# A change to a kernel

A Trainium2 kernel in Tile for eight cores. Each change is traced through the code before it is run; then its result is given, and at the end why.

## The inputs

From the reference program:

~~~python
kernel_name = 'mk_cond_resid_d4_seqx_r4_f61d52'
~~~

The reference program's inputs, by name, type and shape, before any split over the cores:

~~~text
x: bfloat16 [8, 256, 512]
cond_2048: bfloat16 [8, 512]
L0_cond_Wq: bfloat16 [256, 256]
L0_cond_Wk: bfloat16 [256, 256]
L0_cond_Wv: bfloat16 [256, 256]
L0_cond_b: bfloat16 [1]
L1_cond_W_emb: bfloat16 [512, 1024]
L1_cond_b_emb: bfloat16 [1024]
L1_cond_g_norm: bfloat16 [512]
L1_cond_W_qkv: bfloat16 [512, 1536]
L1_cond_g_q: bfloat16 [32]
L1_cond_g_k: bfloat16 [32]
L1_cond_W_out: bfloat16 [512, 512]
L2_cond_W_ih: bfloat16 [512, 1536]
L2_cond_W_hh: bfloat16 [512, 1536]
L2_cond_b_ih: bfloat16 [1536]
L2_cond_b_hh: bfloat16 [1536]
L3_cond_rms_weight: bfloat16 [512]
L3_cond_Wk: bfloat16 [512, 512]
L3_cond_Wo: bfloat16 [512, 512]
L3_cond_ln_gamma: bfloat16 [512]
L3_cond_ln_beta: bfloat16 [512]
~~~

## The kernel

This version passes the check below. Lines that stand in the diff are not repeated here, as marked.

~~~python
from contextlib import ExitStack
import concourse.bass as bass
import concourse.tile as tile
from concourse import mybir
from concourse.masks import make_identity
from concourse.replica_groups import get_cc_xor_peer_info
F32 = mybir.dt.float32
BF = mybir.dt.bfloat16
AF = mybir.ActivationFunctionType
OP = mybir.AluOpType
AX = mybir.AxisListType
P = 128
NEG = -1e30
SWEEPS = 6
ENG = mybir.EngineType
def input_shard_spec():
    return {"x": (("core_a", "core_b", "hbm"), None, None)}
def kernel(tc, ins, outs):
    nc = tc.nc
    PSUM = bass.MemoryType.PSUM
    pid = nc.sync.partition_id()
    NOSYNC = mybir.DependencyInfo(mybir.DependencyClass.NoSync, mybir.DependencyReason.DATA)
    def mm(out, lhsT, rhs, start, stop):
        return nc.tensor.matmul(out, lhsT, rhs, start=start, stop=stop, skip_group_check=True)
    with ExitStack() as ctx:
# ... lines 26 to 51 stand in the diff
            t = wp.tile([P, n], BF, name=name)
            nc.scalar.dma_start(out=t[:], in_=key.rearrange("(k p) -> p k", p=P))
            return t
        def wide(name, key, n, eng):
            t = wp.tile([P, 4, n], BF, name=name)
            eng.dma_start(out=t[:], in_=ins[key][:].rearrange("(k p) n -> p k n", p=P))
            return t
        ident = wp.tile([P, P], BF, name="ident")
        make_identity(nc, ident[:])
        b_emb = col("b_emb", 8, ins["L1_cond_b_emb"][:])
        g_norm = col("g_norm", 4, ins["L1_cond_g_norm"][:])
# ... lines 63 to 72 stand in the diff
        bias_full = wp.tile([P, 2048], BF, name="bias_full")
        nc.gpsimd.memset(bias_full[:], 0.0)
        bi_row = wp.tile([1, 1024], BF, name="bi_row")
        nc.sync.dma_start(out=bi_row[:], in_=ins["L2_cond_b_ih"][0:1024].unsqueeze(0))
        nc.sync.dma_start(out=bias_full[0:1, 0:1536], in_=ins["L2_cond_b_hh"][:].unsqueeze(0))
        nc.sync.dma_start(out=bias_full[0:1, 1536:2048], in_=ins["L2_cond_b_ih"][1024:1536].unsqueeze(0))
        W_ih = wide("W_ih", "L2_cond_W_ih", 1536, nc.sync)
        W_hh = wide("W_hh", "L2_cond_W_hh", 1536, nc.sync)
        qcol = wp.tile([P, 4], BF, name="qcol")
        nc.sync.dma_start(out=qcol[:], in_=cond[1, :].rearrange("(k p) -> p k", p=P))
        rmsw = wp.tile([P, 4], BF, name="rmsw")
        nc.sync.dma_start(out=rmsw[:], in_=ins["L3_cond_rms_weight"][:].rearrange("(k p) -> p k", p=P))
        gam = wp.tile([P, 512], BF, name="gam")
        nc.sync.dma_start(out=gam[:], in_=ins["L3_cond_ln_gamma"][:].unsqueeze(0).to_broadcast([P, 512]))
# ... lines 87 to 104 stand in the diff
        nc.gpsimd.memset(Va[:, :, :, 16:17], 1.0)
        ones_bf = wp.tile([P, P], BF, name="ones_bf")
        nc.gpsimd.memset(ones_bf[:], 1.0)
        ones_f = wp.tile([P, P], F32, name="ones_f")
        nc.gpsimd.memset(ones_f[:], 1.0)
        blk = wp.tile([P, 4], BF, name="blk")
        nc.gpsimd.memset(blk[:], 0.0)
        for j in range(4):
            nc.gpsimd.memset(blk[32 * j:32 * j + 32, j:j + 1], 1.0)
        sel = wp.tile([P, 8, 32], BF, name="sel")
        selg = wp.tile([P, 8, 32], BF, name="selg")
        nc.gpsimd.memset(sel[:], 0.0)
        nc.gpsimd.memset(selg[:], 0.0)
        for m in range(8):
            nc.gpsimd.tensor_scalar_mul(sel[:, m, 4 * m:4 * m + 4], blk[:], 1.0 / 32)
        selT = wp.tile([32, 8, P], BF, name="selT")
        sWr = wp.tile([P, 1536], BF, name="sWr")
        nc.gpsimd.memset(sWr[:], 0.0)
        Va1 = ap.tile([P, 2, 16, 33], BF, name="Va1")
        nc.gpsimd.memset(Va1[:, :, :, 32:33], 1.0)
        every = [ap.tile([P, 7, 512], BF, name="every%d" % a) for a in range(2)]
        for a in range(2):
            nc.gpsimd.memset(every[a][:], 0.0)
        outb = [ap.tile([P, 512], BF, name="outb%d" % a) for a in range(2)]
        rcs = ap.tile([P, 8, 8], F32, name="rcs")
        rcs1 = ap.tile([P, 4, 8], F32, name="rcs1")
        zt = [ap.tile([P, 4, 129], F32, name="zt%d" % c) for c in range(2)]
        ct = [ap.tile([P, 4, 129], BF, name="ct%d" % c) for c in range(2)]
        for c in range(2):
# ... lines 134 to 154 stand in the diff
            for ct in range(2):
                for ot in range(2):
                    nc.tensor.transpose(tp[:, (ct * 2 + ot) * 128:(ct * 2 + ot + 1) * 128],
                                        wn[nm][:, ot, ct * 128:(ct + 1) * 128], ident[:])
# ... lines 159 to 175 stand in the diff
            for ct in range(2):
                mm(ps[:, 0:256], x_nat[:, ct, tt * 128:(tt + 1) * 128], WvT[:, ct, :], ct == 0, ct == 1)
            nc.vector.tensor_copy(Va[:, tt, :, 0:16], ps[:, 0:256].rearrange("p (h d) -> p h d", d=16))
        def xtrans():
            tp = bank(BF, 1024, "tp")
            for tt in range(4):
                for ct in range(2):
                    nc.tensor.transpose(tp[:, (tt * 2 + ct) * 128:(tt * 2 + ct + 1) * 128],
                                        x_nat[:, ct, tt * 128:(tt + 1) * 128], ident[:])
            nc.vector.tensor_copy(xT[:].rearrange("p a c -> p (a c)"), tp[:])
        x1T = ap.tile([P, 4, 256], BF, name="x1T")
        sq = ap.tile([P, 4, 256], BF, name="sq")
        pts0 = {}
        def scores(n):
            p, kt = divmod(n, 4)
            if kt == 0:
                pts0[p] = sp.tile([P, 4, 2, 512], BF, tag="pt", name="pt", bufs=2)
            g = p // 2
            s = bank2("s")
            for i in range(2):
                j = 2 * (p % 2) + i
# ... lines 197 to 211 stand in the diff
            yn = sp.tile([P, 4, 2, 16], BF, tag="yn", name="yn")
            nc.vector.tensor_tensor(yn[:].rearrange("p q h d -> p (q h) d"), yv[:, :, :, 0:16].rearrange("p q h d -> p (q h) d"),
                                    rcs[:, p, :].unsqueeze(2).to_broadcast([P, 8, 16]), OP.mult)
            c = slice(32 * p, 32 * p + 32)
            nc.vector.tensor_tensor(x1T[:, :, c], xT[:, :, c], yn[:].rearrange("p q h d -> p q (h d)"), OP.add)
            nc.vector.tensor_tensor(sq[:, :, c], x1T[:, :, c], x1T[:, :, c], OP.mult)
        qk_sb = [ap.tile([P, 2, 4, 128], BF, name="qk_sb%d" % h) for h in range(2)]
        qkn = ap.tile([P, 8, 256], BF, name="qkn")
        lnt = [ap.tile([P, 129], F32, name="lnt%d" % h) for h in range(2)]
        irs = [ap.tile([P, 128], BF, name="irs%d" % h) for h in range(2)]
        ei = [ap.tile([1, 128], BF, name="ei%d" % h) for h in range(2)]
        rcol = [ap.tile([P, 1], F32, name="rcol%d" % h) for h in range(2)]
        eps_row = wp.tile([1, 32], BF, name="eps_row")
        nc.gpsimd.memset(eps_row[:], 1e-6)
        hold = {}
        def half(hf):
            return slice(128 * hf, 128 * hf + 128)
        def f_ms(hf):
            c = half(hf)
            ms = hold["ms"] = bank(name="ms")
            for tt in range(4):
                mm(ms[:, 0:128], ones_bf[:], sq[:, tt, c], tt == 0, tt == 3)
            for tt in range(4):
                mm(ms[:, 128:129], sq[:, tt, c], ones_bf[:, 0:1], tt == 0, tt == 3)
        def f_irs(hf):
            nc.scalar.activation(lnt[hf][:], hold["ms"][:, 0:129], AF.Ln, scale=1.0 / 512, bias=eps6[:])
# ... lines 238 to 247 stand in the diff
            pv = hold["qk%d" % t]
            if t == 0:
                hold["q2"] = sp.tile([P, 2, 4, 128], BF, tag="q2", name="q2", bufs=1)
            q2 = hold["q2"]
            for m in range(4):
                mm(pv[:, m, :], sWr[:, (4 * t + m) * 128:(4 * t + m + 1) * 128], irs[hf][:], False, m == 3)
            nc.vector.tensor_copy(qk_sb[hf][:, t, :, :], pv)
            if hf:
                nc.scalar.activation(q2[:, t, :, :], pv, AF.Square)
            else:
                nc.vector.tensor_tensor(q2[:, t, :, :], qk_sb[hf][:, t, :, :], qk_sb[hf][:, t, :, :], OP.mult)
        def f_v(hf):
            ps = bank(name="v1")
            for k in range(4):
                mm(ps[:], x1T[:, k, half(hf)], W_qkv[:, k, 1024:1536], k == 0, False)
            mm(ps[:], irs[hf][:], sWr[:, 1024:1536], False, True)
            nc.vector.tensor_scalar(Va1[:, hf, :, 0:32], ps[:].rearrange("p (h d) -> p h d", d=32), rcol[hf][:], None, OP.mult)
        def f_ms2(hf):
            ms2 = hold["ms2"] = bank(name="ms2")
            for m in range(8):
                mm(ms2[0:32, 0:128], sel[:, m, :], hold["q2"][:, m // 4, m % 4, :], m == 0, False)
            mm(ms2[0:32, 0:128], eps_row[:], ei[hf][:], False, True)
        def f_rst(hf):
            ln2 = sp.tile([32, 128], F32, tag="ln2", name="ln2", bufs=1)
            rst = hold["rst"] = sp.tile([32, 128], BF, tag="rst", name="rst", bufs=1)
            nc.scalar.activation(ln2[:], hold["ms2"][0:32, 0:128], AF.Ln)
            nc.scalar.activation(rst[:], ln2[:], AF.Exp, scale=-0.5)
        def f_bc(hf):
            for t in (1, 0):
                ps = bank(name="bc")
                for m in range(4):
                    mm(ps[:, m * 128:(m + 1) * 128], selT[:, 4 * t + m, :], hold["rst"][:], True, True)
                nc.vector.tensor_tensor(qkn[:, 4 * t:4 * t + 4, half(hf)], qk_sb[hf][:, t, :, :],
                                        ps[:].rearrange("p (m c) -> p m c", m=4), OP.mult)
        ss = wp.tile([P, 8], F32, name="ss_sb")
        gs = wp.tile([P, 4], F32, name="gs")
        sh_bf = wp.tile([P, 4], BF, name="sh_bf")
        def mod_ss():
            sps = bank(name="ss")
            for m in range(8):
                for k in range(4):
                    mm(sps[:, m:m + 1], W_emb[:, k, m * 128:(m + 1) * 128], cond_col[:, k:k + 1], k == 0, k == 3)
# ... lines 290 to 299 stand in the diff
                nc.vector.tensor_scalar(w, w, gs[:, k:k + 1], None, OP.mult)
        def small_prep():
            gqk = wp.tile([P, 1], F32, name="gqk")
            nc.gpsimd.tensor_tensor(gqk[:], gq[:], gk[:], OP.mult)
            for m in range(8):
                if m < 4:
                    nc.gpsimd.tensor_scalar(selg[:, m, 4 * m:4 * m + 4], blk[:], gqk[:], float(32 ** -0.5), OP.mult, OP.mult)
                else:
                    nc.gpsimd.tensor_copy(selg[:, m, 4 * m:4 * m + 4], blk[:])
        def small_tr():
            tpb = bank(BF, 1024, "tp")
            for m in range(8):
                nc.tensor.transpose(tpb[0:32, m * 128:(m + 1) * 128], selg[:, m, :], ident[:])
            nc.vector.tensor_copy(selT[:].rearrange("c m p -> c (m p)"), tpb[0:32, :])
        wq3 = wp.tile([P, 4], F32, name="wq3")
        def late_prep():
            nc.gpsimd.tensor_tensor(bias_full[0:1, 0:1024], bias_full[0:1, 0:1024], bi_row[:], OP.add)
            nc.gpsimd.tensor_tensor(wq3[:], qcol[:], rmsw[:], OP.mult)
            for k in range(4):
                nc.gpsimd.tensor_tensor(W_out[:, k, k * 128:(k + 1) * 128], W_out[:, k, k * 128:(k + 1) * 128], ident[:], OP.add)
        WkT = wp.tile([P, 4, 512], BF, name="WkT")
        WoT = wp.tile([P, 4, 512], BF, name="WoT")
        def w3trans(src, dst, h2):
            tp = bank(BF, 1024, "tp")
            for hh in range(2):
                for kt in range(4):
# ... lines 326 to 353 stand in the diff
        ptk = [sp.tile([P, 16, 256], BF, tag="pt", name="ptk%d" % k, bufs=2) for k in range(2)]
        def s1(kt, j0, gs1, q0, q1):
            s = bank2("s1")
            w = q1 - q0
            for x, g in enumerate(gs1):
                for i in range(2):
                    j = 32 * (j0 + i)
                    mm(s[:, i, x * w:(x + 1) * w], qkn[j:j + 32, 4 + g, kt * 128:(kt + 1) * 128],
                       qkn[j:j + 32, g, q0:q1], True, True)
            v = ptk[kt][:].rearrange("p (g j) q -> p j g q", j=4)
# ... lines 364 to 383 stand in the diff
            ov = o[:, 0:264].rearrange("p (q h d) -> p q h d", q=2, h=4)
            for h in range(4):
                for qt in range(2):
                    for kt in range(2):
                        mm(ov[:, qt, h, :], ptk[kt][:, 4 * g + h, qt * 128:(qt + 1) * 128], Va1[:, kt, 4 * g + h, :], kt == 0, kt == 1)
            rc = rcs1[:, g, :]
            nc.vector.reciprocal(rc.rearrange("p (q h) -> p q h", q=2).unsqueeze(3), ov[:, :, :, 32:33])
            on = sp.tile([P, 2, 4, 32], BF, tag="on", name="on")
            nc.vector.tensor_tensor(on[:].rearrange("p q h d -> p (q h) d"), ov[:, :, :, 0:32].rearrange("p q h d -> p (q h) d"),
                                    rc.unsqueeze(2).to_broadcast([P, 8, 32]), OP.mult)
            hold["on%d" % g] = on
        def av1b(g, wo):
            on = hold["on%d" % g]
            tp = bank(BF, 1024, "otp")
            for qt in range(2):
                nc.tensor.transpose(tp[:, qt * 128:(qt + 1) * 128], on[:, qt, :, :].rearrange("p h d -> p (h d)"), ident[:])
            nc.vector.tensor_copy(oT[:, g, :], tp[:, 0:256])
        def av1c(g, wo):
            for m in range(4):
                mm(wo[m // 2][:, (m % 2) * 256:(m % 2 + 1) * 256], W_out[:, g, m * 128:(m + 1) * 128], oT[:, g, :],
# ... lines 404 to 447 stand in the diff
                        mm(T[c][:, u, :], W_ih[:, k, off + u * 128:off + (u + 1) * 128], x2T[:, k, c * CL:(c + 1) * CL], False, k == 3)
        def gh(sw, c):
            rhs = Hb[0][:, c, :, 0:CL] if sw == 1 else Dl[c]
            for T, off, ks in ((R, 0, (0, 1)), (N, 1024, (0, 1)), (R, 0, (2, 3)), (N, 1024, (2, 3)), (Z, 512, (0, 1, 2, 3))):
                for k in ks:
                    for u in range(4):
                        mm(T[c][:, u, :], W_hh[:, k, off + u * 128:off + (u + 1) * 128], rhs[:, k, :], False, True)
        def scan(sw, c, pr):
            H = Hb[sw % 2]
            u = slice(2 * pr, 2 * pr + 2)
            nc.vector.tensor_tensor_scan(H[:, c, u, :].rearrange("p u t -> p (u t)"), zt[c][:, u, :].rearrange("p u t -> p (u t)"),
                                         ct[c][:, u, :].rearrange("p u t -> p (u t)"), 0.0, OP.mult, OP.add)
            if c == 0:
                nc.gpsimd.tensor_copy(ct[1][:, u, 0:1], H[:, 0, u, CL:CL + 1])
        def delta(sw, c, pr):
            if 0 < sw < SWEEPS:
                u = slice(2 * pr, 2 * pr + 2)
                nc.vector.tensor_tensor(Dl[c][:, u, :], Hb[sw % 2][:, c, u, 0:CL], Hb[(sw + 1) % 2][:, c, u, 0:CL], OP.subtract)
        last = None
        for sw in range(SWEEPS + 1):
            for c in range(2):
                if sw == 0:
                    gi(c)
                else:
                    gh(sw, c)
                r = sp.tile([P, 4, CL], BF, tag="r", name="r")
                nc.scalar.activation(r[:], R[c], AF.Sigmoid)
                if sw == 0:
                    nc.scalar.copy(i_n[c][:], I[c])
                t = sp.tile([P, 4, CL], BF, tag="t", name="t")
                nc.vector.tensor_tensor(t[:], N[c], r[:], OP.mult)
                if last:
                    delta(*last, 0)
                t2 = sp.tile([P, 4, CL], BF, tag="t2", name="t2")
                nc.vector.tensor_tensor(t2[:], t[:], i_n[c][:], OP.add)
                if last:
                    scan(*last, 1)
                    delta(*last, 1)
                zc = sp.tile([P, 4, CL], BF, tag="zc", name="zc")
                nc.scalar.activation(zc[:], Z[c], AF.Sigmoid, scale=-1.0)
                n = sp.tile([P, 4, CL], BF, tag="n", name="n")
                nc.scalar.activation(n[:], t2[:], AF.Tanh)
                nc.scalar.activation(zt[c][:, :, 1:], Z[c], AF.Sigmoid)
                nc.vector.tensor_tensor(ct[c][:, :, 1:], zc[:], n[:], OP.mult)
                scan(sw, c, 0)
# ... lines 493 to 515 stand in the diff
            b = slice(4 * a, 4 * a + 4)
            nc.vector.tensor_tensor(brb[:, :, b], br[:, :, b], brx[:, :, b], OP.add)
        def l3_keys(a):
            for m in range(4):
                for k in range(4):
                    mm(kp[a][:, m * 4:(m + 1) * 4], WkT[:, k, m * 128:(m + 1) * 128], brb[:, k, 4 * a:4 * a + 4], k == 0, k == 3)
            kv = kp[a][:, 0:16].rearrange("p (m n) -> p m n", m=4)
# ... lines 523 to 528 stand in the diff
            for k in range(4):
                mm(Y[a][:, k * 128:(k + 1) * 128], x3T[:, k, half(a)], ident[:], k == 0, False)
        l3_sum(0, slice(0, 4))
        l3_brb(0)
        nc.gpsimd.tensor_tensor(x3T[:, :, half(0)], x2T[:, :, half(0)], H[:, 0, :, 1:], OP.add)
        l3_keys(0)
        scan(SWEEPS, 1, 1)
        l3_sum(1, slice(0, 2))
        l3_sum(1, slice(2, 4))
        l3_red(0)
        l3_y(0)
# ... lines 540 to 546 stand in the diff
        l3_y(1)
        l3 = ap.tile([P, 8], F32, name="l3")
        r3 = ap.tile([P, 8], F32, name="r3")
        nc.scalar.activation(l3[:], red[:, 0, :], AF.Ln, scale=1.0 / 512, bias=eps6[:])
        nc.scalar.activation(r3[:], l3[:], AF.Exp, scale=-0.5)
        PB = ap.tile([8, 512], BF, name="PB")
        nc.scalar.copy(PB[:], pb[0:8, :])
        s3 = ap.tile([P, 8], F32, name="s3")
        nc.vector.tensor_tensor(s3[:], red[:, 1, :], r3[:], OP.mult)
        mx = ap.tile([P, 1], F32, name="mx")
        nc.vector.tensor_reduce(mx[:], s3[:], axis=AX.X, op=OP.max, negate=True)
        e3 = ap.tile([P, 8], F32, name="e3")
        es = ap.tile([P, 1], F32, name="es")
        nc.scalar.activation(e3[:], s3[:], AF.Exp, bias=mx[:], accum_out=es[:])
        nc.vector.tensor_tensor(x3b[0][:], Y[0][:], bet[:], OP.add)
        e8 = ap.tile([8, 1], F32, name="e8")
        ed = ap.tile([8, 8], F32, name="ed")
        nc.vector.tensor_tensor(ed[:], e3[0:8, :], ident[0:8, 0:8], OP.mult)
        ri = ap.tile([8, 1], F32, name="ri")
        nc.vector.reciprocal(ri[:], es[0:8, :])
        nc.vector.tensor_reduce(e8[:], ed[:], axis=AX.X, op=OP.add)
        e8b = ap.tile([8, P], BF, name="e8b")
        nc.vector.tensor_scalar(e8b[:], ones_bf[0:8, :], e8[:], ri[:], OP.mult, OP.mult)
        mv = ap.tile([P, 2, 2], F32, name="mv")
        lv = ap.tile([P, 2], F32, name="lv")
        rv = ap.tile([P, 2], F32, name="rv")
        nc.vector.tensor_tensor(x3b[1][:], Y[1][:], bet[:], OP.add)
        for a in range(2):
            mm(Y[a][:], e8b[:], PB[:], False, True)
        u = [sp.tile([P, 512], BF, tag="u", name="u") for a in range(2)]
        for a in range(2):
            bs = ap.tile([P, 6], F32, name="bs%d" % a)
            nc.vector.bn_stats(bs[:], Y[a][:])
            nc.vector.bn_aggr(mv[:, a, :], bs[:])
            nc.scalar.activation(lv[:, a:a + 1], mv[:, a, 1:2], AF.Ln, bias=eps6[:])
            nc.scalar.activation(rv[:, a:a + 1], lv[:, a:a + 1], AF.Exp, scale=-0.5)
            nc.vector.scalar_tensor_tensor(u[a][:], Y[a][:], mv[:, a, 0:1], gam[:], OP.subtract, OP.mult)
            nc.vector.scalar_tensor_tensor(outb[a][:], u[a][:], rv[:, a:a + 1], x3b[a][:], OP.mult, OP.add)
        with tc.collective(replica_groups=[list(range(8))], shared_outs=[every[0][:], every[1][:]], sems=2) as cc:
            cc.wait_entry_barrier(synchronizes=[every[0][:], every[1][:]])
            for a in range(2):
                for arm in tc.SwitchCoreId([mybir.EngineType.Pool], n=256):
                    rank = arm.logical % 8
                    if rank:
                        to = get_cc_xor_peer_info(arm.logical, rank, node_id_4=arm.node_id_4)
                        cc.remote_dma(every[a][:, rank - 1, :], outb[a][:], remote_sem=cc.sems[a], pid=to.peer_pid,
                                      routing_id=to.peer_routing_id, dma_engine_mask=to.peer_dma_mask)
                    else:
                        inc = sum(bin(get_cc_xor_peer_info(arm.logical + r, r, node_id_4=arm.node_id_4).peer_dma_mask).count("1")
                                  for r in range(1, 8))
                        cc.wait_inc(cc.sems[a], inc, acquire=[every[a][:]])
        for a in range(2):
            nc.scalar.dma_start(out=outs[0][0, a * 128:(a + 1) * 128, :], in_=outb[a][:])
            nc.sync.dma_start(out=outs[0][1:8, a * 128:(a + 1) * 128, :].rearrange("r p f -> p r f"), in_=every[a][:])
~~~

## The check

Each version is built for the chip and then run in the instruction-level simulator with its race detector on. The run must end, and the outputs must be finite and agree with the reference within bounds. A version can fail by a data race, a semaphore race, a deadlock, NaN or inf, wrong values, a read of memory that it has not written, or a refusal by the build. The simulator fills memory that was never written with NaN and refuses most reads of bytes that still belong to an earlier tile. Tile gives a tile its slot at its first write; tiles of one tag take their slots in the order in which the code first writes them, while other ready work may be reordered; a deadlock over slots is found when the kernel is built.

## Change 1, to the kernel above

~~~diff
--- before.py
+++ after.py
@@ -26,26 +26,29 @@
         wp = ctx.enter_context(tc.tile_pool(name="w", bufs=1))
         ap = ctx.enter_context(tc.tile_pool(name="act", bufs=1))
         sp = ctx.enter_context(tc.tile_pool(name="sb", bufs=2))
+        pp = ctx.enter_context(tc.tile_pool(name="ps", bufs=4, space=PSUM))
         pctx = ctx.enter_context(ExitStack())
-        pp = pctx.enter_context(tc.tile_pool(name="ps", bufs=2, space=PSUM))
+        pa = pctx.enter_context(tc.tile_pool(name="pa", bufs=2, space=PSUM))
         def bank(dt=F32, n=512, name="bk"):
             return pp.tile([P, n], dt, tag="a", name=name, bufs=4)
         def bank2(name):
-            return pp.tile([P, 2, 512], F32, tag="s", name=name, bufs=2)
+            return pa.tile([P, 2, 512], F32, tag="s", name=name, bufs=2)
         warm = wp.tile([P, 512], BF, name="warm")
         nc.vector.memset(warm[:], 0.0)
-        x_nat = wp.tile([P, 2, 512], BF, name="x_nat")
-        nc.sync.dma_start(out=x_nat[:], in_=ins["x"][0].rearrange("(a p) t -> p a t", p=P))
-        wn = {}
-        for i, nm in enumerate(("Wk", "Wq", "Wv")):
-            t = wp.tile([P, 2, 256], BF, name="n" + nm)
-            nc.scalar.dma_start(out=t[:], in_=ins["L0_cond_" + nm][:].rearrange("(a p) c -> p a c", p=P))
-            wn[nm] = t
+        nc.scalar.preload_act_table_set("natural_log_exp_and_others")
         cond = ins["cond_2048"]
         mask_b = wp.tile([P, 512], BF, name="mask_b")
         nc.sync.dma_start(out=mask_b[:], in_=cond[bass.ds(pid, 1), :].to_broadcast([P, 512]))
-        b_row = wp.tile([1, 1], BF, name="b_row")
-        nc.scalar.dma_start(out=b_row[:], in_=ins["L0_cond_b"][:].unsqueeze(0))
+        wn = {nm: wp.tile([P, 2, 256], BF, name="n" + nm) for nm in ("Wk", "Wq", "Wv")}
+        def wload(nm, eng):
+            eng.dma_start(out=wn[nm][:], in_=ins["L0_cond_" + nm][:].rearrange("(a p) c -> p a c", p=P))
+        wload("Wk", nc.scalar)
+        x_nat = wp.tile([P, 2, 512], BF, name="x_nat")
+        nc.sync.dma_start(out=x_nat[:], in_=ins["x"][0].rearrange("(a p) t -> p a t", p=P))
+        wload("Wq", nc.scalar)
+        b_col = wp.tile([P, 1], BF, name="b_col")
+        nc.sync.dma_start(out=b_col[:], in_=ins["L0_cond_b"][:].unsqueeze(0).to_broadcast([P, 1]))
+        wload("Wv", nc.scalar)
         cond_col = wp.tile([P, 4], BF, name="cond_col")
         nc.sync.dma_start(out=cond_col[:], in_=cond[bass.ds(pid, 1), :].rearrange("o (k p) -> p (o k)", p=P))
         def col(name, n, key):
@@ -63,10 +66,10 @@
         gq = wp.tile([P, 1], BF, name="gq")
         gk = wp.tile([P, 1], BF, name="gk")
         W_emb = wide("W_emb", "L1_cond_W_emb", 1024, nc.sync)
+        W_qkv = wide("W_qkv", "L1_cond_W_qkv", 1536, nc.sync)
         for t, k in ((gq, "L1_cond_g_q"), (gk, "L1_cond_g_k")):
             for j in range(4):
                 nc.sync.dma_start(out=t[32 * j:32 * j + 32, :], in_=ins[k][:].unsqueeze(1))
-        W_qkv = wide("W_qkv", "L1_cond_W_qkv", 1536, nc.sync)
         Wk3 = wide("Wk3", "L3_cond_Wk", 512, nc.sync)
         Wo3 = wide("Wo3", "L3_cond_Wo", 512, nc.sync)
         W_out = wide("W_out", "L1_cond_W_out", 512, nc.sync)
@@ -87,18 +90,16 @@
         bet = wp.tile([P, 512], BF, name="bet")
         nc.sync.dma_start(out=bet[:], in_=ins["L3_cond_ln_beta"][:].unsqueeze(0).to_broadcast([P, 512]))
         one_row = wp.tile([P, 512], BF, name="one_row")
-        comb = wp.tile([P, 512], BF, name="comb")
-        e16 = wp.tile([P, 4, 32], BF, name="e16")
         wT = {}
         for nm in ("Wk", "Wq"):
             wT[nm] = wp.tile([P, 2, 16, 32], BF, name="T" + nm)
         nc.vector.memset(wT["Wk"][:], 0.0)
-        nc.gpsimd.memset(wT["Wq"][:], 0.0)
-        nc.vector.memset(comb[:], 0.0)
-        nc.vector.memset(e16[:], 0.0)
-        nc.vector.memset(e16[0:1, :, 16:17], 1.0)
+        nc.vector.memset(wT["Wq"][:], 0.0)
         nc.vector.memset(one_row[:], 0.0)
         nc.vector.memset(one_row[0:1, :], 1.0)
+        ccol = wp.tile([P, 1], F32, name="ccol")
+        ccol4 = wp.tile([P, 1], F32, name="ccol4")
+        b_f = wp.tile([P, 1], F32, name="b_f")
         eps6 = wp.tile([P, 1], F32, name="eps6")
         nc.vector.memset(eps6[:], 1e-6)
         Va = wp.tile([P, 4, 16, 17], BF, name="Va")
@@ -134,21 +135,23 @@
             nc.gpsimd.memset(zt[c][:, :, 0:1], 0.0)
         nc.gpsimd.tensor_copy(ct[0][:, :, 0:1], cond_col[:].unsqueeze(2))
         ctx.enter_context(tc.manual_schedule(engines={ENG.PE, ENG.Activation, ENG.DVE}))
-        nc.scalar.preload_act_table_set("natural_log_exp_and_others")
-        wps = bank(name="warm")
-        for _ in range(8):
-            mm(wps[:], warm[:, 0:128], warm[:], True, True)
-        mmax = wp.tile([1, 1], F32, name="mmax")
-        nc.vector.tensor_reduce(mmax[:], mask_b[0:1, :], axis=AX.X, op=OP.max)
-        b4 = wp.tile([1, 1], F32, name="b4")
-        nc.vector.tensor_scalar_mul(b4[:], b_row[:], 4.0)
-        t0 = wp.tile([1, 512], F32, name="t0")
-        t1 = wp.tile([1, 512], F32, name="t1")
-        nc.vector.tensor_scalar(t0[:], mask_b[0:1, :], -1.0, mmax[:], OP.mult, OP.add)
-        nc.vector.tensor_scalar(t1[:], mask_b[0:1, :], b4[:], None, OP.mult)
-        nc.vector.scalar_tensor_tensor(comb[0:1, :], t0[:], 4.0 * NEG, t1[:], OP.mult, OP.add)
+        def keep_warm(n):
+            wps = bank(name="warm")
+            for _ in range(n):
+                mm(wps[:], warm[:, 0:128], warm[:], True, True)
+        keep_warm(7)
+        nc.vector.tensor_reduce(ccol[:], ident[:].rearrange("p (a b) -> p b a", b=32)[:, 16, :], axis=AX.X, op=OP.add)
+        nc.vector.tensor_scalar_mul(ccol4[:], ccol[:], 4.0)
+        mmax = wp.tile([P, 1], F32, name="mmax")
+        nc.vector.tensor_reduce(mmax[:], mask_b[:], axis=AX.X, op=OP.max)
+        nc.vector.tensor_copy(b_f[:], b_col[:])
         xm = wp.tile([P, 2, 512], BF, name="xm")
         nc.vector.tensor_tensor(xm[:], x_nat[:], mask_b[:].unsqueeze(1).to_broadcast([P, 2, 512]), OP.mult)
+        t0 = wp.tile([P, 512], F32, name="t0")
+        t1 = wp.tile([P, 512], BF, name="t1")
+        comb = wp.tile([P, 512], BF, name="comb")
+        nc.scalar.activation(t0[:], mask_b[:], AF.Identity, scale=-1.0, bias=mmax[:])
+        nc.scalar.activation(t1[:], mask_b[:], AF.Copy, scale=b_f[:])
         WvT = wp.tile([P, 2, 256], BF, name="WvT")
         def wtrans(nm):
             tp = bank(BF, 1024, "tp")
@@ -159,17 +162,21 @@
             if nm == "Wv":
                 nc.vector.tensor_copy(WvT[:].rearrange("p a o -> p (a o)"), tp[:, 0:512])
             else:
-                (nc.scalar.copy if nm == "Wk" else nc.vector.tensor_copy)(wT[nm][:, :, :, 0:16].rearrange("p a h d -> p (a h) d"),
+                nc.vector.tensor_copy(wT[nm][:, :, :, 0:16].rearrange("p a h d -> p (a h) d"),
                                tp[:, 0:512].rearrange("p (q d) -> p q d", d=16))
         QT = wp.tile([P, 4, 512], BF, name="QT")
         KT = wp.tile([P, 4, 512], BF, name="KT")
         def proj(g, which):
-            for nm, dst, src, aug in ((("Wk", KT, xm, comb), ("Wq", QT, x_nat, one_row))[which],):
-                ps = bank(name="qk")
-                for ct in range(2):
-                    mm(ps[:], wT[nm][:, ct, 4 * g:4 * g + 4, :].rearrange("p h d -> p (h d)"), src[:, ct, :], ct == 0, False)
-                mm(ps[:], e16[:].rearrange("p j d -> p (j d)"), aug[:], False, True)
-                (nc.scalar.copy if g == 0 and nm == "Wq" else nc.vector.tensor_copy)(dst[:, g, :], ps[:])
+            nm, dst, src = (("Wk", KT, xm), ("Wq", QT, x_nat))[which]
+            ps = bank(name="qk")
+            for ct in range(2):
+                mm(ps[:], wT[nm][:, ct, 4 * g:4 * g + 4, :].rearrange("p h d -> p (h d)"), src[:, ct, :], ct == 0, ct == 1)
+            if nm == "Wk":
+                nc.vector.scalar_tensor_tensor(dst[:, g, :], comb[:], ccol4[:], ps[:], OP.mult, OP.add)
+            elif g:
+                nc.vector.tensor_scalar(dst[:, g, :], ps[:], ccol[:], None, OP.add)
+            else:
+                nc.scalar.activation(dst[:, g, :], ps[:], AF.Identity, bias=ccol[:])
         xT = wp.tile([P, 4, 256], BF, name="xT")
         def vproj(tt):
             ps = bank(name="v")
@@ -197,15 +204,16 @@
                 mm(s[:, i, :], KT[32 * j:32 * j + 32, g, kt * 128:(kt + 1) * 128], QT[32 * j:32 * j + 32, g, :], True, True)
             nc.scalar.activation(pts0[p][:, kt, :, :], s[:], AF.Exp, scale=0.25)
         ys = {}
-        def av(p, i):
-            if i == 0:
+        def av(p, kt):
+            if kt == 0:
                 ys[p] = bank(name="y")
             y, pt = ys[p], pts0[p]
             yv = y[:, 0:4 * 2 * 17].rearrange("p (q h d) -> p q h d", q=4, h=2)
-            for qt in range(4):
-                for kt in range(4):
-                    mm(yv[:, qt, i, :], pt[:, kt, i, qt * 128:(qt + 1) * 128], Va[:, kt, 2 * p + i, :], kt == 0, kt == 3)
-            if i == 0:
+            for i in range(2):
+                for qt in range(4):
+                    mm(yv[:, qt, i, :], pt[:, kt, i, qt * 128:(qt + 1) * 128], Va[:, kt, 2 * p + i, :],
+                       kt == 0 and i == 0 and qt == 0, kt == 3)
+            if kt < 3:
                 return
             rc = rcs[:, p, :].rearrange("p (q h) -> p q h", q=4).unsqueeze(3)
             nc.vector.reciprocal(rc, yv[:, :, :, 16:17])
@@ -238,10 +246,11 @@
             nc.scalar.activation(irs[hf][:], lnt[hf][:, 0:128], AF.Exp, scale=0.5)
             nc.scalar.activation(rcol[hf][:], lnt[hf][:, 128:129], AF.Exp, scale=-0.5)
             nc.scalar.activation(ei[hf][:], lnt[hf][0:1, 0:128], AF.Exp)
-        def f_qk(hf, t):
-            pv = bank(name="qk1")[:].rearrange("p (m c) -> p m c", m=4)
-            hold["qk%d" % t] = pv
-            for m in range(4):
+        def f_qk(hf, t, ms=range(4)):
+            if 0 in ms:
+                hold["qk%d" % t] = bank(name="qk1")[:].rearrange("p (m c) -> p m c", m=4)
+            pv = hold["qk%d" % t]
+            for m in ms:
                 for k in range(4):
                     mm(pv[:, m, :], W_qkv[:, k, (4 * t + m) * 128:(4 * t + m + 1) * 128], x1T[:, k, half(hf)], m == 0 and k == 0, False)
         def f_aug(hf, t):
@@ -290,10 +299,14 @@
             nc.vector.tensor_tensor(ss[:], sps[:, 0:8], b_emb[:], OP.add)
             nc.vector.scalar_tensor_tensor(gs[:], ss[:, 0:4], 1.0, g_norm[:], OP.add, OP.mult)
             nc.vector.tensor_copy(sh_bf[:], ss[:, 4:8])
-        def mod_sw(j):
-            vps = bank(name="swv")
-            for k in range(4):
+        def mod_sw(j, ks=range(4)):
+            if 0 in ks:
+                hold["sw"] = bank(name="swv")
+            vps = hold["sw"]
+            for k in ks:
                 mm(vps[0:1, :], sh_bf[:, k:k + 1], W_qkv[:, k, 512 * j:512 * j + 512], k == 0, k == 3)
+            if 3 not in ks:
+                return
             nc.vector.tensor_copy(sWr[0:1, 512 * j:512 * j + 512], vps[0:1, :])
             for k in range(4):
                 w = W_qkv[:, k, 512 * j:512 * j + 512]
@@ -326,28 +339,43 @@
                     nc.tensor.transpose(tp[:, (hh * 4 + kt) * 128:(hh * 4 + kt + 1) * 128],
                                         src[:, kt, (2 * h2 + hh) * 128:(2 * h2 + hh + 1) * 128], ident[:])
             nc.scalar.copy(dst[:, 2 * h2:2 * h2 + 2, :].rearrange("p a k -> p (a k)"), tp[:])
+        def f_v2(hf, ks):
+            if 0 in ks:
+                hold["v"] = bank(name="v1")
+            ps = hold["v"]
+            for k in ks:
+                mm(ps[:], x1T[:, k, half(hf)], W_qkv[:, k, 1024:1536], k == 0, False)
+            if 3 in ks:
+                mm(ps[:], irs[hf][:], sWr[:, 1024:1536], False, True)
+                nc.vector.tensor_scalar(Va1[:, hf, :, 0:32], ps[:].rearrange("p (h d) -> p h d", d=32), rcol[hf][:], None, OP.mult)
         small_prep()
         late_prep()
         fill = {
             0: [lambda: wtrans("Wv")], 1: [lambda: vproj(0), lambda: vproj(1)], 2: [lambda: vproj(2), lambda: vproj(3)],
-            3: [xtrans],
-            4: [lambda: proj(1, 0)], 5: [lambda: proj(1, 1)], 6: [lambda: av(0, 0)], 7: [lambda: av(0, 1), small_tr],
-            8: [lambda: av(1, 0)], 9: [lambda: av(1, 1)], 10: [lambda: proj(2, 0)], 11: [lambda: proj(2, 1)],
-            12: [lambda: av(2, 0), mod_ss], 13: [lambda: av(2, 1)], 14: [lambda: mod_sw(0)], 15: [lambda: mod_sw(1)],
-            16: [lambda: av(3, 0)], 17: [lambda: av(3, 1)], 18: [lambda: proj(3, 0)], 19: [lambda: proj(3, 1)],
-            20: [lambda: av(4, 0), lambda: f_ms(0)], 21: [lambda: av(4, 1), lambda: f_irs(0)], 22: [lambda: f_qk(0, 0)], 23: [lambda: mod_sw(2)],
-            24: [lambda: av(5, 0), lambda: f_aug(0, 0)], 25: [lambda: av(5, 1)], 26: [lambda: f_qk(0, 1)], 27: [lambda: f_aug(0, 1)],
-            28: [lambda: av(6, 0), lambda: f_ms2(0)], 29: [lambda: av(6, 1), lambda: f_rst(0)], 30: [lambda: f_v(0)], 31: [lambda: f_bc(0)],
+            3: [xtrans], 4: [lambda: proj(1, 0)], 5: [lambda: proj(1, 1)], 6: [small_tr], 7: [lambda: proj(2, 0)],
+            8: [lambda: proj(2, 1)], 9: [mod_ss], 10: [lambda: mod_sw(0, (0, 1))], 11: [lambda: mod_sw(0, (2, 3))],
+            12: [lambda: mod_sw(1, (0, 1))], 13: [lambda: mod_sw(1, (2, 3))], 14: [lambda: mod_sw(2, (0, 1))],
+            15: [lambda: mod_sw(2, (2, 3))], 16: [lambda: proj(3, 0)], 17: [lambda: proj(3, 1)],
+            18: [lambda: f_ms(0), lambda: f_qk(0, 0, (0, 1))], 19: [lambda: f_irs(0), lambda: f_qk(0, 0, (2, 3))],
+            20: [lambda: f_qk(0, 1, (0, 1)), lambda: f_aug(0, 0)], 21: [lambda: f_qk(0, 1, (2, 3))], 22: [lambda: f_aug(0, 1)],
+            24: [lambda: f_ms2(0)], 25: [lambda: f_rst(0)], 26: [lambda: f_bc(0)],
+            27: [lambda: f_v2(0, (0, 1))], 28: [lambda: f_v2(0, (2, 3))],
+            30: [lambda: keep_warm(1)], 31: [lambda: keep_warm(1)],
         }
         wtrans("Wk")
         wtrans("Wq")
+        nc.vector.scalar_tensor_tensor(comb[:], t0[:], NEG, t1[:], OP.mult, OP.add)
+        keep_warm(1)
         proj(0, 0)
         proj(0, 1)
+        keep_warm(2)
         scores(0)
         for n in range(32):
             if n < 31:
                 scores(n + 1)
-            for f in fill[n]:
+            if n:
+                av((n - 1) // 4, (n - 1) % 4)
+            for f in fill.get(n, ()):
                 f()
         oT = ap.tile([P, 4, 256], BF, name="oT")
         x2T = ap.tile([P, 4, 256], BF, name="x2T")
@@ -364,20 +392,21 @@
             nc.scalar.activation(v[:, j0:j0 + 2, gs1[0]:gs1[-1] + 1, q0:q1],
                                  s[:].rearrange("p i (x q) -> p i x q", q=w), AF.Exp)
         al = (0, 1, 2, 3)
-        av(7, 0)
         s1(0, 0, al, 0, 128)
-        av(7, 1)
+        av(7, 3)
         s1(0, 2, al, 0, 128)
+        keep_warm(2)
+        f_ms(1)
+        w3trans(Wk3, WkT, 0)
+        f_irs(1)
         f_qk(1, 0)
-        f_ms(1)
-        f_irs(1)
         f_qk(1, 1)
         f_aug(1, 0)
         f_aug(1, 1)
-        f_v(1)
+        f_v2(1, range(4))
         f_ms2(1)
         f_rst(1)
-        w3trans(Wk3, WkT, 0)
+        w3trans(Wk3, WkT, 1)
         f_bc(1)
         def av1(g, wo):
             o = bank(name="o")
@@ -404,44 +433,58 @@
                    g == 0 and m % 2 == 0, g == 3)
         s1(0, 0, al, 128, 256)
         s1(0, 2, al, 128, 256)
+        keep_warm(1)
         s1(1, 0, (0, 1), 0, 256)
+        keep_warm(1)
         s1(1, 2, (0, 1), 0, 256)
+        keep_warm(1)
         wo = [bank(name="wo%d" % i) for i in range(2)]
         s1(1, 0, (2, 3), 0, 256)
         av1(0, wo)
         s1(1, 2, (2, 3), 0, 256)
+        pctx.close()
+        pg = ctx.enter_context(tc.tile_pool(name="pg", bufs=1, space=PSUM))
+        CL = 128
+        def gview(t):
+            return t[:].rearrange("p (u t) -> p u t", u=4)
+        R, Z = [[gview(pg.tile([P, 512], F32, tag="%s%d" % (nm, c), name="%s%d" % (nm, c))) for c in range(2)] for nm in "RZ"]
+        def gbias(T, boff, last):
+            for u in range(4):
+                mm(T[:, u, :], bias_full[:, boff + u * 128:boff + (u + 1) * 128], one_row[:, 0:CL], u == 0, last)
         av1(1, wo)
         av1b(0, wo)
         av1b(1, wo)
+        av1(2, wo)
+        av1(3, wo)
         av1c(0, wo)
         av1c(1, wo)
-        av1(2, wo)
-        av1(3, wo)
         av1b(2, wo)
+        gbias(R[0], 0, False)
         av1c(2, wo)
         av1b(3, wo)
+        gbias(Z[0], 512, False)
         av1c(3, wo)
         nc.scalar.preload_act_table(AF.Sigmoid)
-        for i in range(2):
-            nc.vector.tensor_tensor(x2T[:, 2 * i:2 * i + 2, :], wo[i][:].rearrange("p (m c) -> p m c", m=2), x1T[:, 2 * i:2 * i + 2, :], OP.add)
-        pctx.close()
-        pg = ctx.enter_context(tc.tile_pool(name="pg", bufs=1, space=PSUM))
-        CL = 128
-        def gbank(name, dt=F32, n=512):
-            return pg.tile([P, n], dt, tag=name[:2], name=name)
+        gbias(R[1], 0, False)
+        gbias(Z[1], 512, False)
+        for hf in range(2):
+            for i in range(2):
+                nc.vector.tensor_tensor(x2T[:, 2 * i:2 * i + 2, half(hf)],
+                                        wo[i][:].rearrange("p (m c) -> p m c", m=2)[:, :, half(hf)], x1T[:, 2 * i:2 * i + 2, half(hf)], OP.add)
         Hb = [ap.tile([P, 2, 4, 129], BF, name="Hb%d" % i) for i in range(2)]
         Dl = [ap.tile([P, 4, CL], BF, name="Dl%d" % c) for c in range(2)]
         i_n = [ap.tile([P, 4, CL], BF, name="i_n%d" % c) for c in range(2)]
-        R, Z, I, N = [[gbank("%s%d" % (nm, c))[:].rearrange("p (u t) -> p u t", u=4) for c in range(2)] for nm in "RZIN"]
+        I, N = [], []
         for c in range(2):
-            for T, boff, last in ((R, 0, False), (N, 1024, True), (I, 1536, False), (Z, 512, False)):
-                for u in range(4):
-                    mm(T[c][:, u, :], bias_full[:, boff + u * 128:boff + (u + 1) * 128], one_row[:, 0:CL], u == 0, last)
+            for L, nm, boff in ((I, "I", 1536), (N, "N", 1024)):
+                L.append(gview(bank(name="%s%d" % (nm, c))))
         br = ap.tile([P, 4, 8], F32, name="br")
         brx = ap.tile([P, 4, 8], F32, name="brx")
         x3T = ap.tile([P, 4, 256], BF, name="x3T")
         tl = {}
         def gi(c):
+            gbias(I[c], 1536, False)
+            gbias(N[c], 1024, True)
             for T, off in ((R, 0), (I, 1024), (Z, 512)):
                 for u in range(4):
                     for k in range(4):
@@ -493,23 +536,17 @@
                 last = (sw, c)
             if sw == 0:
                 nc.vector.tensor_reduce(brx[:], x2T[:].rearrange("p k (b t) -> p k b t", b=8), axis=AX.X, op=OP.add)
-                w3trans2 = ((Wk3, WkT, 1), (Wo3, WoT, 0), (Wo3, WoT, 1))
-                for src, dst, h2 in w3trans2:
-                    tp = gbank("I%d" % (h2 if src is Wo3 else 0), BF, 1024)
-                    for hh in range(2):
-                        for kt in range(4):
-                            nc.tensor.transpose(tp[:, (hh * 4 + kt) * 128:(hh * 4 + kt + 1) * 128],
-                                                src[:, kt, (2 * h2 + hh) * 128:(2 * h2 + hh + 1) * 128], ident[:])
-                    nc.scalar.copy(dst[:, 2 * h2:2 * h2 + 2, :].rearrange("p a k -> p (a k)"), tp[:])
+                w3trans(Wo3, WoT, 0)
+                w3trans(Wo3, WoT, 1)
         nc.scalar.preload_act_table_set("natural_log_exp_and_others")
         H = Hb[SWEEPS % 2]
         brb = ap.tile([P, 4, 8], BF, name="brb")
         x3b = [ap.tile([P, 512], BF, name="x3b%d" % a) for a in range(2)]
         st = ap.tile([P, 2, 2, 4, 4], F32, name="st")
         red = ap.tile([P, 2, 8], F32, name="red")
-        kp = [gbank("I%dkp" % a) for a in range(2)]
-        sc = [gbank("N%dsc" % a) for a in range(2)]
-        Y = [gbank("R%dY" % a) for a in range(2)]
+        kp = [bank(name="kp%d" % a) for a in range(2)]
+        sc = {}
+        Y = [pg.tile([P, 512], F32, tag="R%d" % a, name="Y%d" % a) for a in range(2)]
         def l3_sum(a, k):
             nc.vector.tensor_reduce(br[:, k, 4 * a:4 * a + 4], H[:, a, k, 1:].rearrange("p k (b t) -> p k b t", b=4), axis=AX.X, op=OP.add)
         def l3_brb(a):
@@ -523,6 +560,7 @@
             nc.scalar.activation(st[:, a, 0, :, :], kv, AF.Square)
             nc.vector.tensor_tensor(st[:, a, 1, :, :], kv, wq3[:].unsqueeze(2).to_broadcast([P, 4, 4]), OP.mult)
         def l3_red(a):
+            sc[a] = bank(name="sc%d" % a)
             nc.tensor.matmul(sc[a][:, 0:32], ones_f[:], st[:, a, :, :, :].rearrange("p q m n -> p (q m n)"), start=True, stop=True)
             nc.vector.tensor_reduce(red[:, :, 4 * a:4 * a + 4], sc[a][:, 0:32].rearrange("p (q m n) -> p q n m", q=2, m=4), axis=AX.X, op=OP.add)
         def l3_y(a):
@@ -540,7 +578,7 @@
         l3_brb(1)
         nc.vector.tensor_tensor(x3T[:, :, half(1)], x2T[:, :, half(1)], H[:, 1, :, 1:], OP.add)
         l3_keys(1)
-        pb = gbank("Z0pb")
+        pb = bank(name="pb")
         for k in range(4):
             mm(pb[0:8, :], brb[:, k, :], WoT[:, k, :], k == 0, k == 3)
         l3_red(1)
~~~

### Trace

1. The diff in order.
   - Pools: `pp` (tag "a", 4 PSUM banks) moves to `ctx`. A new pool `pa` (tag "s", 2 x 2 banks) sits in `pctx`.
   - Loads: `wload`, `x_nat` and `b_col` are reordered, and `b_col` becomes [P,1]. `W_qkv` loads earlier.
   - `comb` and `e16` are dropped from the setup. `ccol`, `ccol4` and `b_f` are added.
   - `keep_warm` is added. `t0`, `t1` and `comb` become [P,512], with two of the operations on ScalarE.
   - `proj` adds the mask term at evacuation instead of by a third matmul.
   - `av(p, i)` becomes `av(p, kt)`, with a new start flag.
   - `f_qk`, `mod_sw` and `f_v2` take partial index sets.
   - The `fill` table is rewritten, and the main loop calls `av((n - 1) // 4, (n - 1) % 4)`.
   - The tail is reordered. `pctx.close()` comes earlier, and `pg` holds only R and Z. I, N, kp, sc and pb move to tag "a".

2. PSUM space: tag "a" takes 4 banks and `pa` takes 2 x 4 KiB = 4 banks, which makes 8. After `pctx.close()`, `pg` has R0, R1, Z0 and Z1, again 4 + 4 = 8. That fits exactly.

3. Does the mask row still land on row 16 of each head? `ident[:].rearrange("p (a b) -> p b a", b=32)[:, 16, :]` gives [P,4]; its sum is 1 where p % 32 = 16 and 0 elsewhere. `comb` is finite on every partition, since `t0` is at least 0 and bounded, so zero times it stays 0. `ccol4` supplies the factor 4 that was in `4.0 * NEG`. `scalar_tensor_tensor` has one tensor in PSUM (`ps`) and one in SBUF, which the Trainium skill's PSUM page permits for VectorE. `comb` is issued before `proj(0, 0)`, and `ccol` at the start. This closes.

4. Is the new accumulation flag right in `av`? For one p the matmul with kt=0, i=0, qt=0 starts and clears the whole bank's bits. The other seven 17-column regions of kt=0 then find clear bits and overwrite, and kt=1..3 add. The Trainium skill's PSUM page names this idiom: `first_mm` only on the first matmul, with disjoint columns. This closes.

5. Slots of tag "pt" (2). `scores(8)`, issued in trip n=7, takes the slot of `pts0[0]`, whose last reader `av(0, 3)` is in trip 4. `scores(28)` in trip 27 needs `pts0[5]`, read last in trip 24. `ptk[0]` needs `pts0[6]`, finished in trip 28. `ptk[1]` needs `pts0[7]`, finished by `av(7, 3)` before `s1(1, ...)`. No cycle.

6. Slots of tag "a" (4) over the loop. Trip 18 has y(4), `ms` and `qk0` live, three. Trip 20 frees y(4) first, then holds `qk0` and `qk1`. Trip 25 has y(6) and `ms2`; trip 27 has y(6) and `v1`. Warm tiles have no reader and free after their matmuls. The maximum never demands a slot freed by later PE work.

7. Slots of tag "a" in the tail. I0, N0, I1 and N1 are first written in `gi(0)` and `gi(1)`, after the `x2T` additions have read `wo`. I0 and I1 end with `nc.scalar.copy(i_n[c][:], I[c])`, so the two `w3trans` calls take their places. kp0 and sc0 follow, with N0 and N1 finished in sweep 6, and then kp1 and `pb`. `Y` shares tags R0 and R1 and is first written after R is last read. No cycle.

8. Do partial calls use values that are ready? `f_ms(0)` in trip 18 reads `sq` columns 0..127, that is p=0..3; `av(3, 3)` runs in trip 16. `mod_sw(2, (2, 3))` in trip 15 precedes `f_qk(0, 0, ...)` in trip 18, and scaling of `W_qkv` occurs only when 3 is in `ks`, after all four matmuls. `proj(1, ...)` in trips 4 and 5 precedes `scores(8)`; `proj(2, ...)` in 7 and 8 precedes `scores(16)`; `proj(3, ...)` in 16 and 17 precedes `scores(24)`. These all hold.

9. The moved read of `Va`. Each `av(p, kt)` reads `Va[:, kt, 2 * p + i, :]`, 17 columns. Who writes columns 0..15? Only `vproj(tt)`, with `nc.vector.tensor_copy(Va[:, tt, :, 0:16], ...)`. The printed memset covers only `Va[:, :, :, 16:17]`. Trips by hand, in the order scores, `av`, then fill:
   - n=0: `scores(1)`, no `av`, then `wtrans("Wv")`.
   - n=1: `scores(2)`, then `av(0, 0)` reading `Va[:, 0, 0:2, :]`, and only after it `vproj(0)` and `vproj(1)` from `fill[1]`.
   - n=2: `av(0, 1)` reads `Va[:, 1, ...]`, written in trip 1; then `vproj(2)` and `vproj(3)`.
   - n=3: `av(0, 2)` reads `Va[:, 2, ...]`, written in trip 2; then `xtrans`.
   - n=4: `av(0, 3)` reads tile 3 and `xT`, both ready.

10. Is there anything that moves `vproj(0)` ahead of `av(0, 0)`? The PE, Activation and DVE run under `manual_schedule`, so their code order stands. Dependence tracking treats the later `Va` copy as a write after the read, which makes it wait for the read; it is not a source for it. In the old table the first `av` came in trip 6, after all four `vproj`. Now columns 0..15 of `Va[:, 0, 0:2, :]` are bytes no instruction has written when the first `av` matmul takes them as its moving operand. `Va` sits in pool `w` with one buffer, and its slot starts at the column-16 memset. On the printed lines the bytes are therefore never-written memory, which the simulator holds as NaN.

11. Consequence: in `av(0, 0)` all eight regions receive an unwritten operand, so y(0), and then `x1T` and `sq` columns 0..31, would carry NaN. The unwritten read precedes every output.

12. Weighing. Slots, banks, start flags and the partial calls close. The read in trip 1 is certain on every schedule and is met early. The forecast is a read of memory never written, with NaN as its visible trace; a report under NaN is the nearest alternative.

Verdict before the run: it reads memory that it has not written, or goes out of bounds (chance of passing: 4 in 100).

### Result

The version read memory that it had not written, or went out of bounds.

~~~text
concourse.bass_interp.WorkerFailure: Worker process crashed during simulation: 1 (exit code 1), 2 (exit code 1), 3 (exit code 1), 4 (exit code 1), 5 (exit code 1), 6 (exit code 1), 7 (exit code 1), 8 (exit code 1)
Worker 1 raised RuntimeError: Attempt to read data for sbuf tensor Va_187 (id: 39) accessed memory that's partially uninitialized
(The other workers' errors are in this exception's `raised`, and on stderr.)
~~~

## Trying a fix

Step 9 found this: on each worker, `Va_187` is `Va`, and "partially uninitialized" fits column 16 written while columns 0..15 are not, when `av(0, 0)` reads. `vproj(0)` must follow `wtrans("Wv")` in trip 0, which leaves the new `av` order intact.

~~~diff
--- before.py
+++ after.py
@@ -352,5 +352,5 @@
         late_prep()
         fill = {
-            0: [lambda: wtrans("Wv")], 1: [lambda: vproj(0), lambda: vproj(1)], 2: [lambda: vproj(2), lambda: vproj(3)],
+            0: [lambda: wtrans("Wv"), lambda: vproj(0)], 1: [lambda: vproj(1)], 2: [lambda: vproj(2), lambda: vproj(3)],
             3: [xtrans], 4: [lambda: proj(1, 0)], 5: [lambda: proj(1, 1)], 6: [small_tr], 7: [lambda: proj(2, 0)],
             8: [lambda: proj(2, 1)], 9: [mod_ss], 10: [lambda: mod_sw(0, (0, 1))], 11: [lambda: mod_sw(0, (2, 3))],
~~~

`vproj(0)` now runs in trip 0, after `WvT` is written and before `av(0, 0)`. Tiles 1, 2 and 3 are written in trips 1, 2 and 2 and read in trips 2, 3 and 4. No tile is added: the `v` bank is released after its copy, before `y` needs to be held, so tag "a" stays within 4. The remaining risk is a later fault that the early stop hid; the recounted slots and partial calls make a pass likely. Chance of passing: 86 in 100.

The patched version passed the check.

The run confirms that the patch removes the refused read and that no second fault that the check finds was hidden behind it; the patched version was not run on a chip. It cures the fault by moving the producer ahead of its reader. It gives up only the place of `vproj(0)` in trip 1. "on each worker" goes too far: the printed text names `Va_187` for worker 1 alone. "must follow `wtrans("Wv")` in trip 0" is too strong: both calls could stand before the loop.

## Why change 1 failed

By the page's statement of the check, a read of memory not written fails, and the code order of the trace makes a copy that comes after a read wait for it instead of feeding it. Before the change the first `av` stood in `fill` trip 6, after every `vproj`.

A chip would be harmed as well (not run): by the code, the matmul would take whatever SBUF bytes lay there into the attention sums, with no later rewrite of that partial sum.

The trace in hindsight. The forecast was right, by the real cause. Step 9 decided it by listing the writers of `Va` and walking trips 0 to 4; step 10 closed the possible rescue by reordering.

One phrase is false, and the verdict does not rest on it. Step 1 says that `t0`, `t1` and `comb` become [P,512], but `comb` was already `wp.tile([P, 512], BF, name="comb")` before the change; only `t0` and `t1` grew, from [1, 512], and `comb` is now computed on every partition instead of on row 0 alone.

The first result settles step 12's doubt: the refused read came before any NaN report. The pass of the patched version agrees with what steps 2 to 8 concluded about slots, banks, start flags and partial calls.

To carry over. When a consumer is moved earlier, as here from a late slot of a schedule table into the loop itself, list every writer of each operand and walk the first trips in code order, including the order of the two calls inside one trip.
